# The ordering phase: rank accumulation split into two PSUM halves with a semaphore each

A Trainium2 kernel in raw Bass, reviewed for correctness before it was run.

## The reference

~~~python
import numpy as np
import jax
import jax.numpy as jnp
def _softmax(x, axis=-1):
    return jax.nn.softmax(x, axis=axis)
def _gelu(x):
    return jax.nn.gelu(x, approximate=True)
def _silu(x):
    return jax.nn.silu(x)
def _sigmoid(x):
    return jax.nn.sigmoid(x)
def _layernorm(x, axis=-1, eps=1e-05):
    m = jnp.mean(x, axis=axis, keepdims=True)
    v = jnp.var(x, axis=axis, keepdims=True)
    return (x - m) / jnp.sqrt(v + eps)
def _scatter_add(tgt, idx, src, axis=0):
    return tgt.at[idx].add(src)
def _segment_sum(src, seg, n):
    return jax.ops.segment_sum(src, seg, n)
kernel_name = 'mk_gnn_resnorm_d4_gnn_r8_2075d3'
def setup_inputs(seed: int=0):
    np.random.seed(seed)
    _w = jnp.asarray
    def _rec_inputs():
        import jax
        import jax.numpy as jnp
        _gk = jax.random.key(seed)
        x = -0.0005121 + 1.001 * jax.random.normal(jax.random.fold_in(_gk, 1), (12500, 32), jnp.float32)
        _s = jax.random.randint(jax.random.fold_in(_gk, 2), (100000,), 0, 12500, jnp.int32)
        _d = jax.random.randint(jax.random.fold_in(_gk, 3), (100000,), 0, 12500, jnp.int32)
        _loop = jnp.arange(12500, dtype=jnp.int32)
        src = jnp.concatenate([_s, _d, _loop])
        dst = jnp.concatenate([_d, _s, _loop])
        _o = jnp.argsort(dst, stable=True)
        src = src[_o]
        dst = dst[_o]
        edge_attr_32 = -0.00010739 + 0.99994 * jax.random.normal(jax.random.fold_in(_gk, 12), (212500, 32), jnp.float32)
        edge_weight = jax.random.uniform(jax.random.fold_in(_gk, 14), (212500,), jnp.float32, 0.0, 1)
        return (x, src, dst, edge_attr_32, edge_weight)
    x, src, dst, edge_attr_32, edge_weight = _rec_inputs()
    def _L0_gnn_setup():
        import jax, jax.numpy as jnp
        import numpy as np
        N_NODES = 12500
        N_EDGES = 200000
        F_IN = 32
        F_OUT = 32
        key = jax.random.key(seed)
        kx, kr, kc, kv, kw = jax.random.split(key, 5)
        x = jax.random.normal(kx, (N_NODES, F_IN), dtype=jnp.float32)
        rows = jnp.sort(jax.random.randint(kr, (N_EDGES,), 0, N_NODES, dtype=jnp.int64))
        cols = jax.random.randint(kc, (N_EDGES,), 0, N_NODES, dtype=jnp.int64)
        vals = jax.random.uniform(kv, (N_EDGES,), dtype=jnp.float32)
        weight = jax.random.normal(kw, (F_IN, F_OUT), dtype=jnp.float32) / np.sqrt(F_IN)
        return {'x': x, 'rows': rows, 'cols': cols, 'vals': vals, 'weight': weight}
    _L0_gnn_all = _L0_gnn_setup()
    _L0_gnn_in = {k: v for k, v in _L0_gnn_all.items() if k in ('weight',)}
    del _L0_gnn_all
    def _L1_gnn_setup():
        import jax, jax.numpy as jnp
        import numpy as np
        N_NODES = 6250
        N_EDGES = 100000
        C_IN = 32
        C_OUT = 32
        BN_EPS = 1e-05
        def batch_norm(h, gamma, beta):
            mean = jnp.mean(h, axis=0)
            var = jnp.mean((h - mean) ** 2, axis=0)
            return (h - mean) * jax.lax.rsqrt(var + BN_EPS) * gamma + beta
        key = jax.random.key(seed)
        ks = jax.random.split(key, 8)
        x = jax.random.normal(ks[0], (N_NODES, C_IN), dtype=jnp.float32)
        edge_index = jax.random.randint(ks[1], (2, N_EDGES), 0, N_NODES, dtype=jnp.int64)
        s1 = 1.0 / np.sqrt(2 * C_IN)
        s2 = 1.0 / np.sqrt(C_OUT)
        W1 = jax.random.uniform(ks[2], (2 * C_IN, C_OUT), jnp.float32, -s1, s1)
        b1 = jax.random.uniform(ks[3], (C_OUT,), jnp.float32, -s1, s1)
        W2 = jax.random.uniform(ks[4], (C_OUT, C_OUT), jnp.float32, -s2, s2)
        b2 = jax.random.uniform(ks[5], (C_OUT,), jnp.float32, -s2, s2)
        gamma1 = jnp.ones((C_OUT,), jnp.float32)
        beta1 = jnp.zeros((C_OUT,), jnp.float32)
        gamma2 = jnp.ones((C_OUT,), jnp.float32)
        beta2 = jnp.zeros((C_OUT,), jnp.float32)
        return {'x': x, 'W1': W1, 'b1': b1, 'gamma1': gamma1, 'beta1': beta1, 'W2': W2, 'b2': b2, 'gamma2': gamma2, 'beta2': beta2, 'edge_index': edge_index}
    _L1_gnn_all = _L1_gnn_setup()
    _L1_gnn_in = {k: v for k, v in _L1_gnn_all.items() if k in ('W1', 'b1', 'gamma1', 'beta1', 'W2', 'b2', 'gamma2', 'beta2')}
    del _L1_gnn_all
    def _L2_gnn_setup():
        import jax, jax.numpy as jnp
        import numpy as np
        N_NODES = 12500
        N_EDGES = 200000
        NUM_FEATURES = 32
        HIDDEN = 64
        def _gcn_conv(h, W, b, src, dst, norm, inv_deg, n_nodes):
            h = h @ W
            msg = h[src] * norm[:, None]
            agg = jax.ops.segment_sum(msg, dst, num_segments=n_nodes)
            agg = agg + h * inv_deg[:, None]
            return agg + b
        key = jax.random.key(seed)
        k_x, k_e, k_w1, k_b1, k_w2, k_b2 = jax.random.split(key, 6)
        X = jax.random.normal(k_x, (N_NODES, NUM_FEATURES), dtype=jnp.float32)
        connections = jax.random.randint(k_e, (2, N_EDGES), 0, N_NODES, dtype=jnp.int64)
        W1 = jax.random.normal(k_w1, (NUM_FEATURES, HIDDEN), dtype=jnp.float32) / np.sqrt(NUM_FEATURES)
        b1 = jnp.zeros((HIDDEN,), dtype=jnp.float32)
        W2 = jax.random.normal(k_w2, (HIDDEN, NUM_FEATURES), dtype=jnp.float32) / np.sqrt(HIDDEN)
        b2 = jnp.zeros((NUM_FEATURES,), dtype=jnp.float32)
        return {'X': X, 'connections': connections, 'W1': W1, 'b1': b1, 'W2': W2, 'b2': b2}
    _L2_gnn_all = _L2_gnn_setup()
    _L2_gnn_in = {k: v for k, v in _L2_gnn_all.items() if k in ('W1', 'b1', 'W2', 'b2')}
    del _L2_gnn_all
    def _L3_gnn_setup():
        import jax, jax.numpy as jnp
        import numpy as np
        N_NODES = 12500
        N_EDGES = 50000
        D = 32
        EH = 128
        STEPS = 6
        def _gru_cell(x, h, wih, whh, bih, bhh):
            gi = x @ wih.T + bih
            gh = h @ whh.T + bhh
            ir, iz, inn = jnp.split(gi, 3, axis=-1)
            hr, hz, hn = jnp.split(gh, 3, axis=-1)
            r = jax.nn.sigmoid(ir + hr)
            z = jax.nn.sigmoid(iz + hz)
            n = jnp.tanh(inn + r * hn)
            return (1.0 - z) * n + z * h
        key = jax.random.key(seed)
        ks = jax.random.split(key, 12)
        s = 0.05
        return {'n_feat': jax.random.normal(ks[0], (N_NODES, D), jnp.float32), 'e_feat': jax.random.normal(ks[1], (N_EDGES, D), jnp.float32), 'src': jax.random.randint(ks[2], (N_EDGES,), 0, N_NODES, jnp.int32), 'dst': jax.random.randint(ks[3], (N_EDGES,), 0, N_NODES, jnp.int32), 'lin0_w': jax.random.normal(ks[4], (D, D), jnp.float32) * s, 'lin0_b': jnp.zeros((D,), jnp.float32), 'en1_w': jax.random.normal(ks[5], (EH, D), jnp.float32) * s, 'en1_b': jnp.zeros((EH,), jnp.float32), 'en2_w': jax.random.normal(ks[6], (D * D, EH), jnp.float32) * s, 'en2_b': jnp.zeros((D * D,), jnp.float32), 'conv_bias': jnp.zeros((D,), jnp.float32), 'gru_wih': jax.random.normal(ks[7], (3 * D, D), jnp.float32) * s, 'gru_whh': jax.random.normal(ks[8], (3 * D, D), jnp.float32) * s, 'gru_bih': jnp.zeros((3 * D,), jnp.float32), 'gru_bhh': jnp.zeros((3 * D,), jnp.float32)}
    _L3_gnn_all = _L3_gnn_setup()
    _L3_gnn_in = {k: v for k, v in _L3_gnn_all.items() if k in ('lin0_w', 'lin0_b', 'en1_w', 'en1_b', 'en2_w', 'en2_b', 'conv_bias', 'gru_wih', 'gru_whh', 'gru_bih', 'gru_bhh')}
    del _L3_gnn_all
    return {'x': x, 'src': src, 'dst': dst, 'edge_attr_32': edge_attr_32, 'edge_weight': edge_weight, 'L0_gnn_weight': _L0_gnn_in['weight'], 'L1_gnn_W1': _L1_gnn_in['W1'], 'L1_gnn_b1': _L1_gnn_in['b1'], 'L1_gnn_gamma1': _L1_gnn_in['gamma1'], 'L1_gnn_beta1': _L1_gnn_in['beta1'], 'L1_gnn_W2': _L1_gnn_in['W2'], 'L1_gnn_b2': _L1_gnn_in['b2'], 'L1_gnn_gamma2': _L1_gnn_in['gamma2'], 'L1_gnn_beta2': _L1_gnn_in['beta2'], 'L2_gnn_W1': _L2_gnn_in['W1'], 'L2_gnn_b1': _L2_gnn_in['b1'], 'L2_gnn_W2': _L2_gnn_in['W2'], 'L2_gnn_b2': _L2_gnn_in['b2'], 'L3_gnn_lin0_w': _L3_gnn_in['lin0_w'], 'L3_gnn_lin0_b': _L3_gnn_in['lin0_b'], 'L3_gnn_en1_w': _L3_gnn_in['en1_w'], 'L3_gnn_en1_b': _L3_gnn_in['en1_b'], 'L3_gnn_en2_w': _L3_gnn_in['en2_w'], 'L3_gnn_en2_b': _L3_gnn_in['en2_b'], 'L3_gnn_conv_bias': _L3_gnn_in['conv_bias'], 'L3_gnn_gru_wih': _L3_gnn_in['gru_wih'], 'L3_gnn_gru_whh': _L3_gnn_in['gru_whh'], 'L3_gnn_gru_bih': _L3_gnn_in['gru_bih'], 'L3_gnn_gru_bhh': _L3_gnn_in['gru_bhh']}
def reference(x, src, dst, edge_attr_32, edge_weight, L0_gnn_weight, L1_gnn_W1, L1_gnn_b1, L1_gnn_gamma1, L1_gnn_beta1, L1_gnn_W2, L1_gnn_b2, L1_gnn_gamma2, L1_gnn_beta2, L2_gnn_W1, L2_gnn_b1, L2_gnn_W2, L2_gnn_b2, L3_gnn_lin0_w, L3_gnn_lin0_b, L3_gnn_en1_w, L3_gnn_en1_b, L3_gnn_en2_w, L3_gnn_en2_b, L3_gnn_conv_bias, L3_gnn_gru_wih, L3_gnn_gru_whh, L3_gnn_gru_bih, L3_gnn_gru_bhh):
    import jax
    import jax.numpy as jnp
    def _L0_gnn_ref(x, rows, cols, vals, weight):
        import jax, jax.numpy as jnp
        import numpy as np
        N_NODES = 12500
        N_EDGES = 200000
        F_IN = 32
        F_OUT = 32
        gathered = x[cols] * vals[:, None]
        z = jax.ops.segment_sum(gathered, rows, num_segments=x.shape[0])
        return z @ weight
    def _L1_gnn_ref(x, W1, b1, gamma1, beta1, W2, b2, gamma2, beta2, edge_index):
        import jax, jax.numpy as jnp
        import numpy as np
        N_NODES = 6250
        N_EDGES = 100000
        C_IN = 32
        C_OUT = 32
        BN_EPS = 1e-05
        def batch_norm(h, gamma, beta):
            mean = jnp.mean(h, axis=0)
            var = jnp.mean((h - mean) ** 2, axis=0)
            return (h - mean) * jax.lax.rsqrt(var + BN_EPS) * gamma + beta
        row, col = (edge_index[0], edge_index[1])
        ef = jnp.concatenate([x[row], x[col]], axis=-1)
        h = jax.nn.relu(batch_norm(ef @ W1 + b1, gamma1, beta1))
        h = jax.nn.relu(batch_norm(h @ W2 + b2, gamma2, beta2))
        out = jax.ops.segment_sum(h, row, num_segments=x.shape[0])
        return out
    def _L2_gnn_ref(X, connections, W1, b1, W2, b2):
        import jax, jax.numpy as jnp
        import numpy as np
        N_NODES = 12500
        N_EDGES = 200000
        NUM_FEATURES = 32
        HIDDEN = 64
        def _gcn_conv(h, W, b, src, dst, norm, inv_deg, n_nodes):
            h = h @ W
            msg = h[src] * norm[:, None]
            agg = jax.ops.segment_sum(msg, dst, num_segments=n_nodes)
            agg = agg + h * inv_deg[:, None]
            return agg + b
        n_nodes = X.shape[0]
        src, dst = (connections[0], connections[1])
        ones = jnp.ones(src.shape[0], dtype=X.dtype)
        deg = jax.ops.segment_sum(ones, dst, num_segments=n_nodes) + 1.0
        inv_sqrt = jax.lax.rsqrt(deg)
        norm = inv_sqrt[src] * inv_sqrt[dst]
        inv_deg = 1.0 / deg
        h = _gcn_conv(X, W1, b1, src, dst, norm, inv_deg, n_nodes)
        h = _gcn_conv(h, W2, b2, src, dst, norm, inv_deg, n_nodes)
        return jax.nn.relu(h)
    def _L3_gnn_ref(n_feat, e_feat, src, dst, lin0_w, lin0_b, en1_w, en1_b, en2_w, en2_b, conv_bias, gru_wih, gru_whh, gru_bih, gru_bhh):
        import jax, jax.numpy as jnp
        import numpy as np
        N_NODES = 12500
        N_EDGES = 50000
        D = 32
        EH = 128
        STEPS = 6
        def _gru_cell(x, h, wih, whh, bih, bhh):
            gi = x @ wih.T + bih
            gh = h @ whh.T + bhh
            ir, iz, inn = jnp.split(gi, 3, axis=-1)
            hr, hz, hn = jnp.split(gh, 3, axis=-1)
            r = jax.nn.sigmoid(ir + hr)
            z = jax.nn.sigmoid(iz + hz)
            n = jnp.tanh(inn + r * hn)
            return (1.0 - z) * n + z * h
        n_nodes = n_feat.shape[0]
        out = jax.nn.relu(n_feat @ lin0_w.T + lin0_b)
        h = out
        eh = jax.nn.relu(e_feat @ en1_w.T + en1_b)
        w_e = (eh @ en2_w.T + en2_b).reshape(-1, D, D)
        for _ in range(STEPS):
            msg = jnp.einsum('ei,eio->eo', out[src], w_e)
            agg = jax.ops.segment_sum(msg, dst, num_segments=n_nodes) + conv_bias
            m = jax.nn.relu(agg)
            h = _gru_cell(m, h, gru_wih, gru_whh, gru_bih, gru_bhh)
            out = h
        return out
    edge_index = jnp.stack([src, dst])
    x = _layernorm(x + _L0_gnn_ref(x, src, dst, edge_weight, L0_gnn_weight), axis=-1)
    x = _layernorm(x + _L1_gnn_ref(x, L1_gnn_W1, L1_gnn_b1, L1_gnn_gamma1, L1_gnn_beta1, L1_gnn_W2, L1_gnn_b2, L1_gnn_gamma2, L1_gnn_beta2, edge_index), axis=-1)
    x = _layernorm(x + _L2_gnn_ref(x, edge_index, L2_gnn_W1, L2_gnn_b1, L2_gnn_W2, L2_gnn_b2), axis=-1)
    x = _layernorm(x + _L3_gnn_ref(x, edge_attr_32, src, dst, L3_gnn_lin0_w, L3_gnn_lin0_b, L3_gnn_en1_w, L3_gnn_en1_b, L3_gnn_en2_w, L3_gnn_en2_b, L3_gnn_conv_bias, L3_gnn_gru_wih, L3_gnn_gru_whh, L3_gnn_gru_bih, L3_gnn_gru_bhh), axis=-1)
    return x
_drawn_inputs = setup_inputs
def setup_inputs(seed=0):
    import zlib
    import numpy as np
    out = dict(_drawn_inputs(seed))
    spreads = {'L1_gnn_gamma1': (1.0, 0.2),
     'L1_gnn_beta1': (0.0, 0.1),
     'L1_gnn_gamma2': (1.0, 0.2),
     'L1_gnn_beta2': (0.0, 0.1),
     'L2_gnn_b1': (0.0, 0.1),
     'L2_gnn_b2': (0.0, 0.1),
     'L3_gnn_lin0_b': (0.0, 0.1),
     'L3_gnn_en1_b': (0.0, 0.1),
     'L3_gnn_en2_b': (0.0, 0.1),
     'L3_gnn_conv_bias': (0.0, 0.1),
     'L3_gnn_gru_bih': (0.0, 0.1),
     'L3_gnn_gru_bhh': (0.0, 0.1)}
    factors = {}
    for name, (base, spread) in spreads.items():
        noise = np.random.default_rng([zlib.crc32(name.encode()), seed]).standard_normal(out[name].shape)
        drawn = base * np.exp(spread * noise) if base else spread * noise
        out[name] = jnp.asarray(drawn.astype(out[name].dtype))
    for name, factor in factors.items():
        out[name] = (out[name] * factor).astype(out[name].dtype)
    return out
~~~

## The kernel before

This version passed the check below.

Parts that the change does not touch are left out, as marked.

~~~python
from contextlib import ExitStack
import numpy as np
import concourse.bass as bass
from concourse import mybir
ALU = mybir.AluOpType
ACT = mybir.ActivationFunctionType
AX = mybir.AxisListType.X
F32 = mybir.dt.float32
BF16 = mybir.dt.bfloat16
I32 = mybir.dt.int32
P = 128
N = 12500
D = 32
E = 212500
NB = 100
LO = N // NB
CHUNK = 4096
CC = CHUNK // P
NCH = -(-E // CHUNK)
EP = NCH * CHUNK
COLS = EP // P
G = 16
NG = -(-((E + NB * (P - 1)) // P) // G)
NG += NG % 2
TILES = NG * G
SPARE = (EP - E + P - 1) // P
TT = TILES + SPARE
PAIRS = TILES
PG = PAIRS // G
TG = -(-E // (P * G))
DT = TG * G
RB = 13
assert PAIRS == (E // P + NB - 1 + G) // G * G and DT * P == EP and TG % RB == 0 and TG % 2 == 0
SR = 4
DR = 2 + D
EH = 128
HID = 64
STEPS = 6
EPS = 1e-5
PLACE = 90
W = NB * D
Q = NB // 4
GD = G * D
def build(nc, a, out):
    top = ExitStack()
    def dram(name, shape, dt=F32):
        return nc.dram_tensor(name, shape, dt).ap()
    class Phase(ExitStack):
# ... lines 49 to 51 left out
        def sb(self, name, shape, dt=F32):
            return self.enter_context(nc.sbuf_tensor(f"{self.tag}_{name}", shape, dt))
        def ps(self, name, shape, dt=F32):
            return self.enter_context(nc.psum_tensor(f"{self.tag}_{name}", shape, dt))
        def sem(self, name):
            s = self.enter_context(nc.semaphore(f"{self.tag}_{name}"))
# ... lines 58 to 81 left out
    with top:
        def sb(name, shape, dt=F32):
            return top.enter_context(nc.sbuf_tensor(name, shape, dt))
# ... lines 85 to 90 left out
        before = sb("before", [P, P])
        band = sb("band", [P, 2 * P - P // 8])
        turn16 = sb("turn16", [P, P // 8])
        same_f = sb("same_f", [P, P])
        eps_t = sb("eps_t", [P, 1])
        X = sb("X", [LO, W])
        acc_room = sb("acc_room", [LO, W + (G - 1) * D])
        ACC = acc_room[:, 0:W]
# ... lines 99 to 103 left out
        with Phase('const') as ph:
            ramp = ph.sb("ramp", [P, P])
            filled, made, done = ph.sem("filled"), ph.sem("made"), ph.sem("done")
            x_in = ph.sem("x_in")
            with nc.Block() as block:
# ... lines 109 to 122 left out
                def _(pool):
                    pool.memset(ident[:, :], 0.0).then_inc(filled, 1)
                    pool.memset(before[:, :], 0.0).then_inc(filled, 1)
                    pool.wait_ge(filled, 2)
                    pool.affine_select(out=ident[:, :], in_=ident[:, :], compare_op=ALU.not_equal, fill=1.0,
                                       base=0, pattern=[[-1, P]], channel_multiplier=1).then_inc(made, 1)
# ... lines 129 to 135 left out
                def _(dve):
# ... lines 137 to 140 left out
                    dve.memset(deg[:, :], 0.0)
                    dve.memset(band[:, :], 0.0)
                    dve.drain()
                    dve.memset(band[:, P - P // 8:P], 1.0)
                    dve.wait_ge(made, 4)
                    dve.tensor_reduce(turn16[:, :], ident[:, :].rearrange("p (n a) -> p a n", a=P // 8), AX, ALU.add)
                    dve.tensor_copy(iota_lo[:, :], ramp[:, 0:LO])
                    dve.tensor_copy(iota_b16[:, :], ramp[:, :])
                    dve.memset(before[:, NB:P], 0.0)
            ph.end()
        with Phase('keys') as ph:
# ... lines 152 to 209 left out
            HG = 16
            HN = COLS // HG
# ... lines 212 to 217 left out
            with nc.Block() as block:
                @block.vector
                def _(dve):
# ... lines 221 to 230 left out
                    def find(n, s):
                        cols = bass.ds(n * HG, HG)
                        wide = [P, HG, LO]
                        dve.tensor_tensor(hit_lo[s][:, :, :], iota_b16[:, None, 0:LO].broadcast_to(wide),
                                          lo16[1][:, cols][:, :, None].broadcast_to(wide), ALU.is_equal)
                        wide = [P, HG, NB]
                        for k in range(2):
                            ins = dve.tensor_tensor(hit_b[k][s][:, :, :], iota_b16[:, None, 0:NB].broadcast_to(wide),
                                                    bucket16[k][:, cols][:, :, None].broadcast_to(wide), ALU.is_equal)
                        ins.then_inc(hits, 1)
                    find(0, 0)
# ... lines 242 to 274 left out
            RW = TILES // 4
# ... lines 276 to 278 left out
                @block.gpsimd
                def _(pool):
                    pool.iota(tile_no[:, :], [[1, TILES]], base=0, channel_multiplier=0,
                              allow_small_or_imprecise_dtypes=True).then_inc(ramp_s, 1)
                @block.tensor
                def _(pe):
                    pe.wait_ge(tiled, 1)
                    pe.matmul(p_first[:, 0:2], before[0:NB, :], tiles_f[:, :], start=True, stop=False)
                    pe.matmul(p_first[:, 0:2], spare[:, :], span[:, :], start=False, stop=True).then_inc(firsts, 1)
                    for k in range(2):
                        pe.wait_ge(begun_s, 1 + 2 * k)
                        for c in range(4):
                            ins = pe.matmul(p_row[c][0:1, 0:RW], ones[0:NB, 0:1], begun[0:NB, c * RW:(c + 1) * RW],
                                            start=True, stop=True)
                        ins.then_inc(rows_s, 1)
                @block.vector
                def _(dve):
                    dve.memset(spare[:, :], 0.0)
                    dve.drain()
                    dve.memset(spare[:, NB:P], 1.0)
                    dve.memset(span[:, 0:1], float(TILES))
                    dve.memset(span[:, 1:2], float(E))
                    dve.tensor_scalar(tiles_i[:, 0:1], total[0][:, :], float(P - 1), None, ALU.add)
                    dve.drain()
                    dve.tensor_scalar(tiles_i[:, 0:1], tiles_i[:, 0:1], 7, None, ALU.arith_shift_right)
                    dve.drain()
                    dve.tensor_copy(tiles_f[:, 0:1], tiles_i[:, 0:1])
                    dve.drain()
                    dve.tensor_scalar(tiles_f[:, 0:1], tiles_f[:, 0:1], 1.0, None, ALU.max)
                    dve.tensor_copy(tiles_f[:, 1:2], total[1][:, :])
                    dve.drain().then_inc(tiled, 1)
                    dve.wait_ge(firsts, 1)
                    dve.tensor_copy(first_t[:, :], p_first[:, 0:2])
                    dve.drain()
                    dve.tensor_scalar(start_s[:, :], first_t[:, 0:1], float(P), None, ALU.mult)
                    dve.tensor_copy(start_d[:, :], first_t[:, 1:2])
                    dve.tensor_copy(first_i[:, :], first_t[:, 1:2])
                    dve.drain()
                    dve.tensor_scalar(first_i[:, :], first_i[:, :], 7, None, ALU.arith_shift_right)
                    dve.drain()
                    dve.tensor_tensor(first_t[:, 1:2], first_i[:, :], iota_p[:, :], ALU.add)
                    dve.drain()
                    dve.wait_ge(ramp_s, 1)
                    for k, off in enumerate((off_s, off_d)):
                        dve.tensor_scalar(begun[:, :], tile_no[:, :], first_t[:, k:k + 1], None,
                                          ALU.is_ge).then_inc(begun_s, 1)
                        dve.wait_ge(rows_s, k + 1)
                        for c in range(4):
                            ins = dve.tensor_scalar(off[:, c * RW:(c + 1) * RW], p_row[c][0:1, 0:RW], -1.0, float(D),
                                                    ALU.add, ALU.mult)
                        ins.then_inc(begun_s, 1)
            ph.end()
        def order(other, bucket_d, lo_d, recs, R, start, cols_of, blank_from):
            FILL = max(f for f in range(1, 64) if (cols_of - blank_from) % f == 0)
            FILLS = (cols_of - blank_from) // FILL
            K = NB + 1
            EARLY, PIECE = 8, 512
            with Phase('order_' + other) as ph:
                bk = [ph.sb(f"bk{s}", [P, CHUNK], BF16) for s in range(2)]
                hit = ph.sb("hit", [P, CHUNK], BF16)
                count = ph.sb("count", [P, CHUNK])
                carry = ph.sb("carry", [P, 1])
                pos = ph.sb("pos", [P, CC], I32)
                row = ph.sb("row", [P, CC], I32)
                PIECES = CHUNK // PIECE
                SPAN = P // PIECES
                own = ph.sb("own", [P, SPAN, CC])
                rank = ph.sb("rank", [P, CC])
                idx = [ph.sb(f"idx{s}", [P, CC], I32) for s in range(2)]
                rec = [ph.sb(f"rec{s}", [P, CC, R]) for s in range(2)]
                far = [ph.sb(f"far{s}", [P, CC], I32) for s in range(2)]
                lot = [ph.sb(f"lot{s}", [P, CC]) for s in range(2)]
                wgt = [ph.sb(f"wgt{s}", [P, CC]) for s in range(2)]
                empty = ph.sb("empty", [P, FILL, R])
                p_pos = ph.ps("p_pos", [P, 512])
                p_zero = ph.ps("p_zero", [P, 512])
                p_run = [ph.ps(f"p_run{s}", [P, PIECE]) for s in range(2)]
                keys_in = [ph.sem(f"keys_in{s}") for s in range(2)]
                rec_in = [ph.sem(f"rec_in{s}") for s in range(2)]
                sent = [ph.sem(f"sent{s}") for s in range(2)]
                keys_free, placed, begun, ranked, indexed, packed, free, blank, filled = (
                    ph.sem(n) for n in ("keys_free", "placed", "begun", "ranked", "indexed", "packed", "free",
                                        "blank", "filled"))
                def chunk(ap, c):
                    return ap[bass.ds(c * CHUNK, CHUNK)]
                with nc.Block() as block:
                    @block.sync
                    def _(sp):
                        sp.wait_ge(blank, 1)
                        for f in range(FILLS):
                            sp.dma_start(recs[:, blank_from + f * FILL:blank_from + (f + 1) * FILL, :], empty[:, :, :]).then_inc(filled, 16)
                        with sp.Fori(0, NCH // 2) as i:
                            for s in range(2):
                                c = i * 2 + s
                                sp.wait_ge(keys_free, c + 1)
                                sp.sem_inc(begun, 1)
                                sp.dma_start(bk[s][0:K, :],
                                             chunk(bucket_d, c)[None, :].broadcast_to([K, CHUNK])).then_inc(keys_in[s], 16)
                                sp.wait_ge(free, c + 1)
                                sp.sem_inc(begun, 1)
                                for to, of in ((far[s], a[other]), (lot[s], lo_d)):
                                    sp.dma_start(to[:, :], chunk(of, c).rearrange("(p t) -> p t", t=CC)).then_inc(rec_in[s], 16)
                                if R == SR:
                                    of = chunk(a["edge_weight"], c).rearrange("(p t) -> p t", t=CC)
                                    sp.dma_start(wgt[s][:, :], of).then_inc(rec_in[s], 16)
                                else:
                                    of = a["edge_attr_32"][bass.ds(c * CHUNK, CHUNK), :].rearrange("(p t) f -> p t f", t=CC)
                                    sp.dma_start(rec[s][:, :, 2:R], of).then_inc(rec_in[s], 16)
                        sp.wait_ge(filled, 16 * FILLS)
                    @block.vector
                    def _(dve):
                        dve.memset(empty[:, :, :], 0.0)
                        dve.memset(p_zero[:, :], 0.0)
                        dve.drain()
                        dve.memset(empty[:, :, 0:1].bitcast(I32), N)
                        dve.memset(empty[:, :, 1:2], -1.0).then_inc(blank, 1)
                        for s in range(2):
                            dve.memset(rec[s][:, :, :], 0.0)
                        dve.tensor_copy(carry[:, :], start[:, :]).then_inc(keys_free, 2)
                        with dve.Fori(0, NCH // 2) as i:
                            for s in range(2):
                                c = i * 2 + s
                                dve.wait_ge(keys_in[s], i * 16 + 16)
                                dve.tensor_scalar(hit[0:K, :], bk[s][0:K, :], iota_p[0:K, :], None,
                                                  ALU.is_equal).then_inc(keys_free, 1)
                                dve.drain()
                                for n in range(CHUNK // PIECE):
                                    cols = slice(n * PIECE, (n + 1) * PIECE)
                                    run = p_run[n % 2]
                                    begin = p_run[(n + 1) % 2][0:K, PIECE - 1:PIECE] if n else carry[0:K, :]
                                    dve.tensor_tensor_scan(run[0:K, :], hit[0:K, cols],
                                                           p_zero[0:K, 0:1].broadcast_to([K, PIECE]), begin,
                                                           ALU.add, ALU.max)
                                    dve.drain()
                                    dve.tensor_tensor(count[0:K, cols], run[0:K, :], hit[0:K, cols],
                                                      ALU.mult).then_inc(placed, 1)
                                dve.tensor_copy(carry[0:K, :], run[0:K, PIECE - 1:PIECE])
                                dve.drain()
                                dve.wait_ge(ranked, c + 1)
                                dve.tensor_tensor(own[:, :, :], p_pos[:, :].rearrange("p (a t) -> p a t", t=CC),
                                                  turn16[:, :, None].broadcast_to([P, SPAN, CC]), ALU.mult)
                                dve.drain()
                                dve.tensor_reduce(rank[:, :], own[:, :, :].rearrange("p a t -> p t a"), AX, ALU.add)
                                dve.drain()
                                dve.tensor_scalar(pos[:, :], rank[:, :], -1.0, None, ALU.add)
                                dve.drain()
                                dve.tensor_scalar(row[:, :], pos[:, :], P - 1, None, ALU.bitwise_and)
                                dve.tensor_scalar(pos[:, :], pos[:, :], 7, None, ALU.arith_shift_right)
                                dve.drain()
                                dve.wait_ge(free, c + 1)
                                dve.scalar_tensor_tensor(out=idx[s][:, :], in0=row[:, :], scalar=float(cols_of),
                                                         in1=pos[:, :], op0=ALU.mult, op1=ALU.add).then_inc(indexed, 1)
                    @block.tensor
                    def _(pe):
                        with pe.Fori(0, NCH) as c:
                            for n in range(PIECES):
                                pe.wait_ge(placed, c * PIECES + (n + 1))
                                ins = pe.matmul(p_pos[:, :], band[0:K, (PIECES - 1 - n) * SPAN:(PIECES - 1 - n) * SPAN + P],
                                                count[0:K, n * PIECE:(n + 1) * PIECE], start=n == 0, stop=n == PIECES - 1)
                            ins.then_inc(ranked, 1)
                    @block.scalar
                    def _(act):
                        with act.Fori(0, NCH // 2) as i:
                            for s in range(2):
                                act.wait_ge(rec_in[s], i * 48 + 48)
                                ins = act.copy(rec[s][:, :, 0].bitcast(I32), far[s][:, :])
                                if R == SR:
                                    act.copy(rec[s][:, :, 2], wgt[s][:, :])
                                act.copy(rec[s][:, :, 1], lot[s][:, :]).then_inc(packed, 1)
                    @block.gpsimd
                    def _(pool):
                        rows = recs.rearrange("p t r -> (p t) r")
                        def send(i, s, first=False):
                            pool.wait_ge(indexed, i * 2 + (s + 1))
                            pool.wait_ge(packed, i * 2 + (s + 1))
                            pool.wait_ge(filled, 16 * FILLS)
                            pool.sem_inc(begun, 1)
                            for t in range(CC):
                                pool.indirect_dma_start(rows, bass.IndirectOffsetOnAxis(ap=idx[s][:, t:t + 1], axis=0),
                                                        rec[s][:, t, :], None).then_inc(sent[s], 16)
                                if t == EARLY - 1 and not first:
                                    pool.wait_ge(sent[1 - s], (i + s) * (16 * CC))
                                    pool.sem_inc(free, 1)
                        pool.sem_inc(free, 2)
                        send(0, 0, first=True)
                        send(0, 1)
                        with pool.Fori(1, NCH // 2) as i:
                            send(i, 0)
                            send(i, 1)
                        pool.wait_ge(sent[1], NCH // 2 * 16 * CC)
                ph.end()
        order("src", dst_bucket, dst_place, by_dst, DR, start_d, TILES, DT)
        order("dst", src_bucket, src_lo, by_src, SR, start_s, TT, 0)
        TMP = sb("TMP", [LO, W])
        add_regs = [nc.vector.alloc_register(f"add_at{j}") for j in range(G)]
        row_regs = [nc.tensor.alloc_register(f"row_at{j}") for j in range(G)]
        slot_regs = [nc.tensor.alloc_register(f"slot_at{j}") for j in range(G)]
        ring_regs = [nc.scalar.alloc_register(f"ring_at{s}") for s in range(2)]
        slot_d = sb("slot_d", [1, PAIRS], I32)
        block_at = sb("block_at", [1, TG], I32)
        def blocks(name, rows, cols, parts, of):
            t = sb(name, [rows * parts, cols * parts])
            weights.append((t, [(t[n * rows:(n + 1) * rows, n * cols:(n + 1) * cols], of) for n in range(parts)]))
            return t
        def column(name, parts, of):
            size = of.shape[0]
            t = sb(name, [size * parts, 1])
            weights.append((t, [(t[n * size:(n + 1) * size, :], of[:, None]) for n in range(parts)]))
            return t
        def across(name, of, rows=P):
            size = of.shape[0]
            t = sb(name, [rows, size])
            weights.append((t, [(t[:, :], of[None, :].broadcast_to([rows, size]))]))
            return t
        weights = []
        w0 = blocks("w0", D, D, 4, a["L0_gnn_weight"])
        w1a = blocks("w1a", D, D, 4, a["L1_gnn_W1"][0:D, :])
        w1b = blocks("w1b", D, D, 4, a["L1_gnn_W1"][D:2 * D, :])
        w12 = blocks("w12", D, D, 4, a["L1_gnn_W2"])
        b1c, g1c, be1c = (column(n, 4, a[f"L1_gnn_{n}"]) for n in ("b1", "gamma1", "beta1"))
        b2r, g2r, be2r = (across(n, a[f"L1_gnn_{n}"]) for n in ("b2", "gamma2", "beta2"))
        w21 = [sb(f"w21{h}", [P, P]) for h in range(2)]
        for h in range(2):
            weights.append((w21[h], [(w21[h][(2 * h + n) * D:(2 * h + n + 1) * D, n * HID:(n + 1) * HID], a["L2_gnn_W1"])
                                     for n in range(2)]))
# ... lines 504 to 548 left out
        def per_bucket(t):
            return t[:, :, None].broadcast_to([LO, NB, D])
        def layer_norm(tag, y, to):
            with Phase(tag) as ph:
# ... lines 553 to 555 left out
                with nc.Block() as block:
                    @block.vector
                    def _(dve):
                        dve.tensor_reduce(m[:, :], f3(y), AX, ALU.add)
                        dve.drain()
                        dve.tensor_scalar(m[:, :], m[:, :], 1.0 / D, None, ALU.mult)
                        dve.drain()
                        dve.tensor_tensor(f3(y), f3(y), per_bucket(m), ALU.subtract).then_inc(centred, 1)
                        dve.wait_ge(squared, 1)
                        dve.tensor_reduce(v[:, :], f3(sq), AX, ALU.add).then_inc(varied, 1)
                        dve.wait_ge(rooted, 1)
                        dve.reciprocal(v[:, :], v[:, :])
# ... lines 568 to 699 left out
        NBUF = max(n for n in range(2, 6) if NG % n == 0)
        HB = 5
        SUMW = -(-W // 512) * 512
        LAG = (NB - 2) // G + 1
# ... lines 704 to 790 left out
        with Phase("l0") as ph:
            SETS, SPAN = NBUF, 2 * NBUF
            TURNS = NG // SPAN
            FIND = 2
# ... lines 795 to 798 left out
            window = ph.sb("window", [1, TILES], I32)
            blank = ph.sb("blank", [LO, GD])
            p_sum = [ph.ps(f"p_sum{s}", [P, GD]) for s in range(2)]
            meta_in = [ph.sem(f"meta_in{r}") for r in range(SETS)]
# ... lines 803 to 805 left out
            with nc.Block() as block:
                @block.sync
                def _(sp):
                    def fetch(g, r):
                        sp.dma_start(mt[r][:, :, :], by_src[:, bass.ds(g * G, G), :]).then_inc(meta_in[r], 16)
                    def step(i, n, again=True, next_to=True):
                        if again:
                            sp.wait_ge(hits, i * SPAN + (n + 1))
                            sp.sem_inc(begun, 1)
                            sp.wait_ge(rows_in[n % SETS], i * (32 * G) + (n // SETS + 1) * (16 * G))
                            sp.sem_inc(begun, 1)
                            fetch(i * SPAN + (n + SETS), n % SETS)
                        if next_to:
                            net.fetch(sp, i * NBUF + (n + 1) // 2, (n + 1) % 2)
# ... lines 820 to 824 left out
                    with sp.Fori(0, TURNS - 1) as i:
                        for n in range(SPAN):
                            step(i, n)
                    for n in range(SPAN):
                        step(TURNS - 1, n, again=n + SETS < SPAN, next_to=n + 1 < SPAN)
                    net.end(sp)
                @block.scalar
                def _(act):
                    def clear(s):
                        act.copy(p_sum[s][0:LO, :], blank[:, :]).then_inc(cleared, 1)
                    net.start_act(act)
                    act.wait_ge(blanked, 1)
# ... lines 837 to 856 left out
                def _(dve):
                    def find(i, n):
                        r = n % SETS
                        dve.wait_ge(meta_in[r], i * 32 + (n // SETS + 1) * 16)
                        dve.wait_ge(summed, i * SPAN + (n + 1))
                        for j in range(G):
                            ins = dve.tensor_scalar(hit[r][:, j, :], iota_lo[:, :], mt[r][:, j, 1:2],
                                                    mt[r][:, j, 2:3], ALU.is_equal, ALU.mult)
                        ins.then_inc(hits, 1)
                    def add(i, n):
                        g = i * SPAN + n
                        dve.load([add_regs[0]], off_s[0:1, bass.ds(g * G, 1)])
                        at = dve.snap(add_regs[0], min_val=0, max_val=W - D)
# ... lines 870 to 873 left out
                    def step(i, n, ahead=True, next_to=True):
# ... lines 875 to 878 left out
                        add(i, n)
                    dve.memset(blank[:, :], 0.0).then_inc(blanked, 1)
                    by_group = off_s[:, :].rearrange("o (m r) -> o m r", r=G)
                    dve.tensor_tensor(window[:, :].rearrange("o (m r) -> o m r", r=G), by_group,
                                      by_group[:, :, 0:1].broadcast_to([1, NG, G]), ALU.subtract).then_inc(windowed, 1)
                    net.start_dve(dve)
                    dve.sem_inc(added, 1)
# ... lines 886 to 888 left out
                    with dve.Fori(0, TURNS - 1) as i:
                        for n in range(SPAN):
                            step(i, n)
                    for n in range(SPAN):
                        step(TURNS - 1, n, ahead=n + FIND < SPAN, next_to=n + 1 < SPAN)
                @block.tensor
                def _(pe):
                    def step(i, n):
                        g, r, s = i * SPAN + n, n % SETS, n % 2
                        net.turn(pe, i * NBUF + n // 2, s)
                        pe.load(row_regs, window[0:1, bass.ds(g * G, G)])
# ... lines 900 to 910 left out
                    with pe.Fori(0, TURNS) as i:
                        for n in range(SPAN):
                            step(i, n)
            ph.end()
        with Phase("pairs") as ph:
            TC = DT // P
            PB = -(-PAIRS // P)
            QP = PAIRS // 4
# ... lines 919 to 937 left out
            with nc.Block() as block:
# ... lines 939 to 952 left out
                def _(dve):
# ... lines 954 to 964 left out
                    for n in range(4):
                        cols = slice(n * QP, (n + 1) * QP)
                        dve.tensor_tensor(tile_of[:, cols], pair_no[:, cols], p_a[n][:, 0:QP], ALU.subtract)
                        dve.tensor_scalar(base_of[:, cols], p_a[n][:, 0:QP], -float(LO), None, ALU.mult)
# ... lines 969 to 974 left out
                    for n in range(4):
                        wide = min(512, PAIRS - n * 512)
                        cols = slice(n * 512, n * 512 + wide)
                        dve.wait_ge(looked, n + 1)
                        dve.tensor_tensor(lo_of[:, cols], p_a[n][:, 0:wide], base_of[:, cols], ALU.add).then_inc(kept, 1)
# ... lines 980 to 986 left out
                def _(pe):
# ... lines 988 to 997 left out
                    for d in range(PB):
                        pe.wait_ge(found, d + 1)
                        at = slice(d % 4 * P, d % 4 * P + width(d))
                        of = tiles_of(d)
                        for k, c in enumerate(of):
# ... lines 1003 to 1009 left out
        def plus_x(dve, q, p):
            cols = slice(q * P, (q + 1) * P)
            return dve.tensor_tensor(TMP[:, cols], X[:, cols], p[0], ALU.add)
        node_products("l0w", ACC, [w0], plus_x)
        layer_norm("l0n", TMP, X)
        def halves(dve, q, p):
            cols = slice(q * P, (q + 1) * P)
            dve.tensor_copy(TMP[:, cols], p[0])
            return dve.tensor_copy(ACC[:, cols], p[1])
# ... lines 1019 to 1028 left out
        with Phase("l1a") as ph:
            SETS, SPAN = NBUF, 2 * NBUF
            TURNS = NG // SPAN
# ... lines 1032 to 1044 left out
            PARTS = G // 4
            AHEAD_F = SETS - 1
            with nc.Block() as block:
# ... lines 1048 to 1094 left out
                def _(pe):
                    pe.sem_inc(near, 2)
                    pe.sem_inc(turned, SETS * PARTS)
                    with pe.Fori(0, TURNS) as i:
                        for n in range(SPAN):
                            g = i * SPAN + n
                            r, s = n % SETS, n % 2
                            pe.load(row_regs, off_s[0:1, bass.ds(g * G, G)])
# ... lines 1103 to 1122 left out
                def _(dve):
# ... lines 1124 to 1145 left out
                    with dve.Fori(0, TURNS - 1) as i:
                        for n in range(SPAN):
                            g = i * SPAN + n
                            ahead = n + AHEAD_F
                            find(i * SPAN + ahead, i * 2 + ahead // SETS, ahead % SETS)
                            join(g, i * 2 + n // SETS, n % SETS, n % 2, i * (SPAN // 2 * 16) + (n // 2 * 16 + 16))
                    last = TURNS - 1
                    for n in range(SPAN):
                        ahead = n + AHEAD_F
                        if ahead < SPAN:
                            find(last * SPAN + ahead, last * 2 + ahead // SETS, ahead % SETS)
                        join(last * SPAN + n, last * 2 + n // SETS, n % SETS, n % 2, last * (SPAN // 2 * 16) + (n // 2 * 16 + 16))
                    dve.wait_ge(tallied, NG + 2)
                    dve.wait_ge(squared, NG + 1)
# ... lines 1160 to 1212 left out
        with Phase("l1b") as ph:
            RING, TURNS = 4, NG // 4
            LAST = NG - 4 * TURNS
# ... lines 1216 to 1227 left out
            with nc.Block() as block:
# ... lines 1229 to 1294 left out
                def _(dve):
# ... lines 1296 to 1298 left out
                    def join(i, r, again=True, next_to=True):
# ... lines 1300 to 1304 left out
                        dve.tensor_tensor(h2[s][:, :].rearrange("p (t f) -> p t f", f=D),
                                          p_h[s][:, :].rearrange("p (t f) -> p t f", f=D),
                                          real[s][:, :, None].broadcast_to([P, G, D]), ALU.mult).then_inc(ready, 1)
                        if next_to:
                            mask(i + (r + 1) // RING, (r + 1) % RING)
# ... lines 1310 to 1328 left out
        with Phase("l1u") as ph:
# ... lines 1330 to 1333 left out
            with nc.Block() as block:
# ... lines 1335 to 1344 left out
                def _(dve):
                    dve.wait_ge(summed, 1)
                    for k in range(2):
                        dve.tensor_reduce(tot[k][:, :], p_a[k][:, :].rearrange("p (t f) -> p f t", f=D), AX, ALU.add)
                    dve.drain()
                    norm_terms(dve, tot[0][:, :], tot[1][:, :], g2r[:, :], be2r[:, :], b2r[:, :], mean[:, :], var[:, :],
                               root[:, :], rooted, scale2[:, :], shift2[:, :], varied)
            ph.end()
        with Phase("l1c") as ph:
            SETS = NBUF
# ... lines 1355 to 1360 left out
            with nc.Block() as block:
# ... lines 1362 to 1377 left out
                def _(dve):
                    wide, spread = [P, G, D], [P, G, LO]
                    dve.memset(p_acc[:, :], 0.0).then_inc(cleared, 1)
                    with dve.Fori(0, NG // SETS) as i:
                        for r in range(SETS):
                            dve.wait_ge(in_[r], i * 32 + 32)
                            v = h[r][:, :].rearrange("p (t f) -> p t f", f=D)
                            dve.tensor_tensor(v, v, scale2[:, None, :].broadcast_to(wide), ALU.mult)
                            dve.tensor_tensor(hit[r][:, :, :], iota_lo[:, None, :].broadcast_to(spread),
                                              mt[r][:, :, 1:2].broadcast_to(spread), ALU.is_equal).then_inc(hits, 1)
                            dve.drain()
                            dve.tensor_tensor(v, v, shift2[:, None, :].broadcast_to(wide), ALU.add).then_inc(moved, 1)
                    dve.wait_ge(summed, NG + SETS)
                    dve.tensor_copy(ACC[:, :], p_acc[0:LO, 0:W])
# ... lines 1392 to 1435 left out
        def gcn_sum(tag, v):
            with Phase(tag) as ph:
                own = ph.sb("own", [LO, W])
                with nc.Block() as block:
                    @block.vector
                    def _(dve):
                        dve.tensor_tensor(f3(ACC), f3(ACC), per_bucket(inv_root), ALU.mult)
                        dve.tensor_tensor(f3(own), f3(v), per_bucket(inv_deg), ALU.mult)
                        dve.drain()
                        dve.tensor_tensor(ACC[:, :], ACC[:, :], own[:, :], ALU.add)
                ph.end()
        store_table("l2t", [(nodes(table), f3(TMP))])
        sum_rows("l2a", table, ACC)
        gcn_sum("l2e", X)
        V = sb("V", [LO, W])
# ... lines 1451 to 1511 left out
        with nc.Block() as block:
            @block.vector
            def _(dve):
                dve.tensor_tensor(f3(V), f3(ACC), b22r[0:LO, None, :].broadcast_to([LO, NB, D]), ALU.add)
                dve.drain()
                dve.tensor_scalar(V[:, :], V[:, :], 0.0, None, ALU.max)
        residual("l2n", V)
        room = sb("room", [P, max(RB * G * D, 2 * W)])
        STATE = room[0:LO, 0:2 * W].rearrange("l (b f) -> l b f", f=2 * D)
# ... lines 1521 to 1529 left out
        def first_state(dve, q, p):
            return dve.tensor_tensor(f3(V)[:, 4 * q:4 * q + 4, :], p[0].rearrange("l (b f) -> l b f", f=D),
                                     lin0b[0:LO, None, :].broadcast_to([LO, 4, D]), ALU.add)
        node_products("l3i", X, [lin0], first_state)
        with nc.Block() as block:
            @block.vector
            def _(dve):
                dve.tensor_scalar(V[:, :], V[:, :], 0.0, None, ALU.max)
                by_group = off_d[:, :].rearrange("o (m r) -> o m r", r=G)
                dve.tensor_tensor(window_d[:, :].rearrange("o (m r) -> o m r", r=G), by_group,
                                  by_group[:, :, 0:1].broadcast_to([1, PG, G]), ALU.subtract)
        gates = sb("gates", [LO, 4 * P])
        with Phase("l3b") as ph:
# ... lines 1543 to 1607 left out
        with nc.Fori(0, STEPS) as step:
            with Phase("l3m") as ph:
                HD = D * D
                OWN = 22
                REST = HD - OWN * D
                RING = 4
# ... lines 1614 to 1629 left out
                LATE, LATER = 2, 8
                LEAD = 8
                PARTS = 4
                MATS, USED, POOLED, MSGS, SUMMED, ADDED, JOINED = 2 * G, 2, RING, RING, 2 * G, 2, 2 * PARTS
                def o_i(t):
                    return t.rearrange("p (o i) -> p o i", i=D)
                def state_of(s, j, n):
                    return xg[s][:, j, None, 0:D].broadcast_to([P, n, D])
                with nc.Block() as block:
                    @block.sync
# ... lines 1640 to 1810 left out
                    def _(dve):
# ... lines 1812 to 1826 left out
                        def reduce(g, s, j, last=False):
# ... lines 1828 to 1831 left out
                            dve.wait_ge(biased, t + 1)
                            dve.tensor_reduce(xg[s][:, j, 2 * D:3 * D], prod[j % RING][:, :, :], AX,
                                              ALU.add).then_inc(msgs, 1)
                        def group(i, s, first=False, adds=True):
# ... lines 1836 to 1994 left out
def kernel(**inputs):
# ... lines 1996 to 1999 left out
    for name, v in arranged(inputs).items():
        arrays[f"in_{name}"] = np.ascontiguousarray(v)
        args[name] = nc.dram_tensor(f"in_{name}", v.shape, mybir.dt.from_np(v.dtype), kind="ExternalInput").ap()
    out = nc.dram_tensor("out_x", (N, D), F32, kind="ExternalOutput").ap()
# ... lines 2004 to 2007 left out
~~~

## The change

The `order` phase places each chunk's 4096 ranks on 128 partitions by accumulating eight banded matmuls in PSUM. The change splits that accumulation into two groups of four pieces, each with its own PSUM bank `p_pos[h]` and its own semaphore `ranked[h]`. VectorE can then pick ranks out of the lower 64 partitions as soon as the first four pieces are done, while TensorE is still finishing the last ones. Each half is masked with `turn16` and reduced into its own half of `rank`, and the index arithmetic after that is unchanged.

~~~diff
--- before.py
+++ after.py
@@ -340,8 +340,9 @@
                 carry = ph.sb("carry", [P, 1])
                 pos = ph.sb("pos", [P, CC], I32)
                 row = ph.sb("row", [P, CC], I32)
                 PIECES = CHUNK // PIECE
+                HALF = PIECES // 2
                 SPAN = P // PIECES
                 own = ph.sb("own", [P, SPAN, CC])
                 rank = ph.sb("rank", [P, CC])
                 idx = [ph.sb(f"idx{s}", [P, CC], I32) for s in range(2)]
@@ -349,17 +350,17 @@
                 far = [ph.sb(f"far{s}", [P, CC], I32) for s in range(2)]
                 lot = [ph.sb(f"lot{s}", [P, CC]) for s in range(2)]
                 wgt = [ph.sb(f"wgt{s}", [P, CC]) for s in range(2)]
                 empty = ph.sb("empty", [P, FILL, R])
-                p_pos = ph.ps("p_pos", [P, 512])
+                p_pos = [ph.ps(f"p_pos{h}", [P, 512]) for h in range(2)]
                 p_zero = ph.ps("p_zero", [P, 512])
                 p_run = [ph.ps(f"p_run{s}", [P, PIECE]) for s in range(2)]
                 keys_in = [ph.sem(f"keys_in{s}") for s in range(2)]
                 rec_in = [ph.sem(f"rec_in{s}") for s in range(2)]
                 sent = [ph.sem(f"sent{s}") for s in range(2)]
-                keys_free, placed, begun, ranked, indexed, packed, free, blank, filled = (
-                    ph.sem(n) for n in ("keys_free", "placed", "begun", "ranked", "indexed", "packed", "free",
-                                        "blank", "filled"))
+                ranked = [ph.sem(f"ranked{h}") for h in range(2)]
+                keys_free, placed, begun, indexed, packed, free, blank, filled = (
+                    ph.sem(n) for n in ("keys_free", "placed", "begun", "indexed", "packed", "free", "blank", "filled"))
                 def chunk(ap, c):
                     return ap[bass.ds(c * CHUNK, CHUNK)]
                 with nc.Block() as block:
                     @block.sync
@@ -413,13 +414,15 @@
                                     dve.tensor_tensor(count[0:K, cols], run[0:K, :], hit[0:K, cols],
                                                       ALU.mult).then_inc(placed, 1)
                                 dve.tensor_copy(carry[0:K, :], run[0:K, PIECE - 1:PIECE])
                                 dve.drain()
-                                dve.wait_ge(ranked, c + 1)
-                                dve.tensor_tensor(own[:, :, :], p_pos[:, :].rearrange("p (a t) -> p a t", t=CC),
-                                                  turn16[:, :, None].broadcast_to([P, SPAN, CC]), ALU.mult)
-                                dve.drain()
-                                dve.tensor_reduce(rank[:, :], own[:, :, :].rearrange("p a t -> p t a"), AX, ALU.add)
+                                for h in range(2):
+                                    half = slice(h * P // 2, (h + 1) * P // 2)
+                                    dve.wait_ge(ranked[h], c + 1)
+                                    dve.tensor_tensor(own[half, :, :], p_pos[h][half, :].rearrange("p (a t) -> p a t", t=CC),
+                                                      turn16[half, :, None].broadcast_to([P // 2, SPAN, CC]), ALU.mult)
+                                    dve.drain()
+                                    dve.tensor_reduce(rank[half, :], own[half, :, :].rearrange("p a t -> p t a"), AX, ALU.add)
                                 dve.drain()
                                 dve.tensor_scalar(pos[:, :], rank[:, :], -1.0, None, ALU.add)
                                 dve.drain()
                                 dve.tensor_scalar(row[:, :], pos[:, :], P - 1, None, ALU.bitwise_and)
@@ -430,13 +433,15 @@
                                                          in1=pos[:, :], op0=ALU.mult, op1=ALU.add).then_inc(indexed, 1)
                     @block.tensor
                     def _(pe):
                         with pe.Fori(0, NCH) as c:
-                            for n in range(PIECES):
-                                pe.wait_ge(placed, c * PIECES + (n + 1))
-                                ins = pe.matmul(p_pos[:, :], band[0:K, (PIECES - 1 - n) * SPAN:(PIECES - 1 - n) * SPAN + P],
-                                                count[0:K, n * PIECE:(n + 1) * PIECE], start=n == 0, stop=n == PIECES - 1)
-                            ins.then_inc(ranked, 1)
+                            for h in range(2):
+                                for n in range(h * HALF, (h + 1) * HALF):
+                                    pe.wait_ge(placed, c * PIECES + (n + 1))
+                                    ins = pe.matmul(p_pos[h][:, :], band[0:K, (PIECES - 1 - n) * SPAN:(PIECES - 1 - n) * SPAN + P],
+                                                    count[0:K, n * PIECE:(n + 1) * PIECE],
+                                                    start=n == h * HALF, stop=n == (h + 1) * HALF - 1)
+                                ins.then_inc(ranked[h], 1)
                     @block.scalar
                     def _(act):
                         with act.Fori(0, NCH // 2) as i:
                             for s in range(2):
~~~

## The check

The check is the build for the chip, then a run in the instruction-level simulator with its race detector on. The run must end, and the outputs must be finite and agree with the reference within bounds. The ways it can end:

A. it passes
B. a data race: two accesses to the same memory (SBUF, PSUM or DRAM) that nothing orders, a PSUM bank conflict among them
C. a semaphore race: a wait that different increments can meet, or an increment or clear that is not ordered with a wait and can change what the wait sees
D. deadlock or hang: instructions wait on each other for ever, whether the build finds the cycle, the simulator stops, or the run times out
E. NaN or inf turns up in an output or on the way
F. wrong values: finite, but they differ from the reference by more than the check allows
G. a read of memory that was never written or still holds another tile's data, or an access out of bounds
H. the build refuses the kernel: no space, an operand or instruction that the hardware rules do not allow, or a check of the builder such as low-precision accumulation
I. the chip stops the program with an error

## The review, before the run

**Which rows each group fills.** `band` holds ones in columns 112..127. The slice for piece n starts at (7−n)·16, so the ones land on output rows 16n..16n+15. With `HALF` = 4, group 0 (pieces 0..3) fills rows 0..63 of `p_pos[0]`. Group 1 (pieces 4..7) fills rows 64..127 of `p_pos[1]`. VectorE reads `p_pos[h][half, :]` with `half` = 0:64 and then 64:128, exactly the filled rows. The other rows hold zeros and are never read. The largest slice end is 112+128 = 240, which is the width of `band`.

**Accumulation flags.** `start=n == h * HALF` is true at pieces 0 and 4, and `stop` at 3 and 7. Each tensor is [128, 512] fp32, one whole 2 KiB bank. The Trainium skill's "PSUM — Partial Sum Buffer" says a group's first matmul clears the written bits of its own bank only. The start at piece 4 therefore cannot disturb `p_pos[0]`. Each value read is still one non-zero term plus zeros, so the numerics are unchanged.

**PSUM space.** The phase now holds `p_pos` ×2, `p_zero` and `p_run` ×2, which is five banks of eight. In `l1c`, `p_acc` is read to a width of 3200 fp32, so it needs seven banks. At most one bank can be held outside the phases, and 5+1 fits.

**PSUM read against write.** VectorE may read `p_pos[0]` while TensorE writes `p_pos[1]`. These are different banks, so there is no collision. TensorE's next write to `p_pos[0]`, at chunk c+1 piece 0, waits for `placed` ≥ 8(c+1)+1. VectorE raises `placed` to that value only in chunk c+1, after both masked reads of chunk c and several drains. `p_pos[1]` is rewritten later still, behind 8(c+1)+5.

**Reuse of `count`.** VectorE rewrites `count` in chunk c+1 only after it has waited for both `ranked[0]` and `ranked[1]`. `ranked[1]` is attached to piece 7, the last matmul of the chunk, which is the same protection as before.

**Semaphore counts.** NCH = ceil(212500/4096) = 52, which is even. `ranked[0]` and `ranked[1]` each rise by one per trip of the 52-trip TensorE loop. VectorE waits for c+1 with c = 2i+s, from 1 to 52. TensorE cannot run a chunk ahead because it needs the next `placed`, so each wait is met by one increment. Both semaphores come from `ph.sem`, as the old one did, and `order` no longer uses the old `ranked`.

**Deadlock.** VectorE issues all eight `placed` increments before it waits on either `ranked[h]`. TensorE needs nothing else, so no cycle exists.

**VectorE hazards: the place that deserves the least trust.** Between the reduce of half 0 and the masked multiply of half 1 there is no drain. The reduce reads `own[0:64]` and writes `rank[0:64]`. The multiply writes `own[64:128]` and reads `turn16[64:128]` and `p_pos[1][64:128]`. These partitions are disjoint. A drain separates each multiply from its reduce, and one follows the loop before `pos` reads all of `rank`. Later drains cover reuse in the next chunk.

**Shapes and partitions.** 512 = 16·32 matches `(a t)` with `t=CC`, and `SPAN` = 16. `turn16[half, :, None]` broadcasts to [64, 16, 32]. All operands of the second half start at partition 64. Only one tensor input is in PSUM and one is in SBUF, so the quadrant hang between two SBUF inputs does not arise.

**Uninitialised reads.** Both halves of `own` and `rank` are written before they are read. Every row of `p_pos[h]` is written by the first matmul of its group.

**Other buffers.** `hit`, `carry`, `idx`, `rec` and the scatter are untouched.

Chances: A 94%, B 2%, C 1%, D 0.5%, E 0.3%, F 0.7%, G 0.5%, H 0.8%, I 0.2%.

Forecast: A

## The result

The version passed the check. It also gave the right result on a Trainium2 chip.

## Why

The split holds because each half has its own bank, its own accumulation group and its own completion count, and the rows read from a bank are the rows that its group fills.

**Rows.** The slice of `band` for piece n starts at `(PIECES - 1 - n) * SPAN`, so its ones at columns 112..127 land on output rows 16n..16n+15. Pieces 0..3 fill rows 0..63 and pieces 4..7 fill rows 64..127. `half = slice(h * P // 2, (h + 1) * P // 2)` gives 0:64 and 64:128. Row 16n+j holds the ranks of piece n, and `turn16` keeps the 32 columns of block a = j, so the row still gets chunk positions 32p..32p+31. The other bank's matmuls put zeros in those rows, so it holds no ranks there.

**Accumulation.** Each group opens with `start=n == h * HALF`, which is piece 0 for `p_pos[0]` and piece 4 for `p_pos[1]`. On the chip, the old condition `start=n == 0`, left in place, would have let the second bank add onto the ranks of the chunk before.

**Two banks.** Every matmul writes all 128 rows, since the slice is P columns wide. With one shared bank, TensorE's piece 4 would write the rows that VectorE reads for half 0, and nothing would order the two. Its start flag would also overwrite them. `p_pos = [ph.ps(f"p_pos{h}", [P, 512]) for h in range(2)]` gives each half a full 2 KiB bank, so the early read touches a bank that TensorE has finished with for this chunk.

**Completion.** `ins.then_inc(ranked[h], 1)` sits inside the loop over h, so `ins` is the last matmul of that half. VectorE waits with `dve.wait_ge(ranked[h], c + 1)`. Each semaphore goes from 0 to 52 over the 52 trips. TensorE cannot give chunk c+1's increment early, because that needs `placed` at 8(c+1)+4 or 8(c+1)+8, which VectorE raises only after both waits of chunk c.

**Reuse.** The next write to `p_pos[0]` waits for `placed` at 8(c+1)+1. VectorE raises that in the next chunk, after both masked reads and the drains behind them. `count` is shared by both groups and is rewritten only after the wait on `ranked[1]`, which follows piece 7. Without that second wait, VectorE would overwrite `count` while TensorE might still read it.

**VectorE's own order.** In each half a `dve.drain()` stands between the masked multiply and the reduce that reads `own`. None stands between the first reduce and the second multiply, and none is needed: one touches partitions 0..63 of `own` and `rank`, the other writes partitions 64..127 of `own`. The drain after the loop comes before `pos` reads all of `rank`.

The run shows no race, no hang and right values, and the chip gave the right result. It does not say how much time the overlap saves, nor what the neighbouring variants named here would have done. Those were not run.

## On a chip

VectorE's read of `p_pos[0]` and TensorE's write of `p_pos[1]` can overlap in time; in one bank and quadrant that would be a collision, which the Trainium skill's "PSUM — Partial Sum Buffer" describes as a chip error with wrong data. The code closes this with two whole-bank tensors. The version also gave the right result on a Trainium2 chip.

## The review in hindsight

The forecast was right. The deciding step was tying the three ranges together: rows 16n..16n+15 from the band slice, pieces 0..3 and 4..7 per group, and partitions 0:64 and 64:128 in the read. With that, the early read of half 0 needs nothing from the later matmuls.

The second decisive step was the reuse chain: `p_pos[0]` is next written behind `placed` at 8(c+1)+1, which VectorE raises only after both reads of chunk c. The review also found that `count` still depends on the wait for `ranked[1]`, which is easy to lose when one wait is split into two.

It named the missing drain between the first reduce and the second multiply as the least trusted place and closed it with disjoint partitions, which is sound. The PSUM space argument, drawn from the reads of `p_acc`, was indirect, but the build bears out that the banks fit.

## What to carry to other kernels

When one accumulation group is split so that a reader can start early, check that each part has its own PSUM bank (or at least writes only its own quadrants of one), its own start flag and its own completion count on its last matmul. Then check that the rows read from each bank are exactly the rows its part fills. Look also for operands shared by all parts, such as `count` here: their reuse must still wait for the last part, not the first.
